# A change to a kernel

A Trainium2 kernel in Tile for eight cores. Each change is traced through the code before it is run; then its result is given, and at the end why.

## The inputs

From the reference program:

~~~python
kernel_name = 'mk_macaron_d1_jaxref_r8_a60bdd'
~~~

The reference program's inputs, by name, type and shape, before any split over the cores:

~~~text
L0_attn_x: bfloat16 [1, 2048, 128]
L0_attn_wq: bfloat16 [128, 128]
L0_attn_w_down: bfloat16 [128, 64]
L0_attn_wk_up: bfloat16 [64, 128]
L0_attn_wv_up: bfloat16 [64, 128]
L0_attn_wo: bfloat16 [128, 128]
L0_ffn_in_proj_w: bfloat16 [384, 128]
L0_ffn_in_proj_b: bfloat16 [384]
L0_ffn_out_proj_w: bfloat16 [128, 128]
L0_ffn_out_proj_b: bfloat16 [128]
L0_ffn_ln1_g: bfloat16 [128]
L0_ffn_ln1_b: bfloat16 [128]
L0_ffn_ln2_g: bfloat16 [128]
L0_ffn_ln2_b: bfloat16 [128]
L0_ffn_wg: bfloat16 [128, 8]
L0_ffn_w1: bfloat16 [8, 128, 512]
L0_ffn_b1: bfloat16 [8, 512]
L0_ffn_w2: bfloat16 [8, 512, 128]
L0_ffn_b2: bfloat16 [8, 128]
~~~

## The kernel

This version passes the check below. Parts that the changes do not touch are left out, as marked.

~~~python
import numpy as np
import ml_dtypes
import concourse.bass as bass
from concourse import mybir
from contextlib import ExitStack
BF = mybir.dt.bfloat16
F32 = mybir.dt.float32
U32 = mybir.dt.uint32
ALU = mybir.AluOpType
AF = mybir.ActivationFunctionType
ALL = [list(range(8))]
CORES = ("core_a", "core_b", "hbm")
LIMIT = 64.0
SCALE = float(1.0 / np.sqrt(np.float32(8.0)))
def input_shard_spec():
    return {
        "L0_ffn_w1": (CORES, None, None),
        "L0_ffn_w2": (CORES, None, None),
        "L0_ffn_b1": (CORES, None),
        "L0_ffn_b2": (CORES, None),
    }
def _shared_table():
    p = np.arange(128)
    ident = np.eye(128)
    center = np.eye(128) - 1.0 / 128
    both = []
    for j in (p % 4, p // 2 % 4):
        both.append(((j[:, None] == j[None]) & (p[:, None] < p[None])).astype(float))
        both.append((j[:, None] == np.arange(4)[None]).astype(float))
    perm = np.zeros((128, 128))
    perm[p, p // 8 * 8 + p % 4 * 2 + p // 4 % 2] = 1
    head = (p[:, None] // 8 % 8 == np.arange(8)[None]).astype(float)
    iota = np.tile(np.arange(8.0), (128, 1))
    return np.concatenate([ident, center, both[0], both[2], perm, both[1], both[3], head, iota], 1).astype(np.float32)
def _core_table():
    p = np.arange(128)
    inv = 1.0 / 10000.0 ** (np.arange(0, 8, 2, dtype=np.float32) / 8)
    freq = inv[(p % 8) // 2]
    out = np.zeros((8, 128, 896), np.float32)
    for c in range(8):
        for a in range(2):
            tok = ((4 * a + p % 4) * 256 + 32 * c + p // 4).astype(np.float32)
            ang = (tok[None] * freq[:, None]).astype(np.float32)
            out[c, :, a * 256 : a * 256 + 128] = np.cos(ang)
            out[c, :, a * 256 + 128 : a * 256 + 256] = np.sin(ang)
        out[c, 0, 512:640] = np.where(p // 16 > c, -1e30, 0.0)
        out[c, 64, 512:640] = out[c, 0, 512:640]
        for f, jj in enumerate((p % 4, p // 2 % 4)):
            for r in range(8):
                for j in range(4):
                    out[c, r * 4 + j, 640 + 128 * f : 768 + 128 * f] = (j < jj) | ((j == jj) & (r < c))
    return out
def kernel(tc, ins, outs):
    nc = tc.nc
    I = {k.replace("L0_ffn_", "").replace("L0_attn_", "a_"): v for k, v in ins.items()}
    out = outs[0]
    bf = ml_dtypes.bfloat16
    shared_d = nc.inline_tensor(_shared_table().astype(bf), name="shared_tab")
    core_d = nc.inline_tensor(_core_table().astype(bf), name="core_tab")
    E = mybir.EngineType
    with ExitStack() as es:
        es.enter_context(tc.manual_schedule(engines={E.PE, E.Activation, E.DVE, E.Pool}))
        wp = es.enter_context(tc.sbuf_pool(name="wp", bufs=1))
        sp = es.enter_context(tc.sbuf_pool(name="sp", bufs=2))
        pp = es.enter_context(tc.sbuf_pool(name="pp", bufs=10))
        early = es.enter_context(ExitStack())
        psP = early.enter_context(tc.psum_pool(name="psP", bufs=7))
        psW = early.enter_context(tc.psum_pool(name="psW", bufs=1))
        psS = psA = psM = None
        def W(shape, dt=BF, name=None):
            return wp.tile(shape, dt, name=name)
        def M(dt=F32, wide=True):
            n = 512 if dt == F32 else 1024
            if psS is None:
                return psP.tile([128, n], dt, name="p", tag="p")
            if wide:
                return psS.tile([128, 2 * n], dt, name="S", tag="S")
            return psM.tile([128, n], dt, name="m", tag="m")
        sh0, sh = W([128, 256], BF, "sh0"), W([128, 408], BF, "sh")
        nc.scalar.dma_start(out=sh0[:], in_=shared_d[:, 0:256])
        ident, center, perm = sh0[:, 0:128], sh0[:, 128:256], sh[:, 256:384]
        before = sh[:, 0:128], sh[:, 128:256]
        page = sh[:, 384:388], sh[:, 388:392]
        head, iota = sh[:, 392:400], sh[:, 400:408]
        wv_s, ow_s = W([128, 128], BF, "wv_s"), W([128, 128], BF, "ow_s")
        nc.scalar.dma_start(out=ow_s[:], in_=I["out_proj_w"][:, :])
        nc.scalar.dma_start(out=wv_s[:], in_=I["in_proj_w"][256:384, :])
        nc.scalar.dma_start(out=sh[:], in_=shared_d[:, 256:664])
        w1_s, w2_s = W([128, 512], BF, "w1_s"), W([128, 4, 128], BF, "w2_s")
        nc.scalar.preload_act_table_set("natural_log_exp_and_others")
        pid = nc.sync.partition_id()
        xv = I["a_x"][0].rearrange("(a j r i) d -> r a i j d", a=2, r=8, i=32)
        x_in = []
        for a in range(2):
            t = W([128, 128], BF, f"x{a}")
            nc.sync.dma_start(out=t[:], in_=xv[bass.ds(pid, 1), a])
            x_in.append(t)
            if a == 0:
                nc.sync.dma_start(out=w1_s[:], in_=I["w1"][0])
                nc.sync.dma_start(out=w2_s[:], in_=I["w2"][0].rearrange("(f p) k -> p f k", p=128))
        ct = W([128, 896], BF, "ct")
        nc.sync.dma_start(out=ct[:], in_=core_d[bass.ds(pid, 1)].rearrange("o p f -> (o p) f"))
        maskK, prior = ct[:, 512:640], (ct[:, 640:768], ct[:, 768:896])
        rowsO, rowsG, rowsB = (W([128, 128], BF, "rows" + n) for n in "OGB")
        for t in (rowsO, rowsG, rowsB):
            nc.vector.memset(t[:], 0.0)
        nc.gpsimd.dma_start(out=rowsO[0:1, :], in_=I["in_proj_b"][256:384].unsqueeze(0))
        nc.gpsimd.dma_start(out=rowsO[1:2, :], in_=I["out_proj_b"][:].unsqueeze(0))
        nc.gpsimd.dma_start(out=rowsG[0:1, :], in_=I["ln1_g"][:].unsqueeze(0))
        nc.gpsimd.dma_start(out=rowsG[1:2, :], in_=I["ln1_b"][:].unsqueeze(0))
        nc.gpsimd.dma_start(out=rowsB[0:4, :], in_=I["b1"][0].rearrange("(f p) -> f p", p=128))
        nc.gpsimd.dma_start(out=rowsB[4:5, :], in_=I["b2"][:, :])
        nc.gpsimd.dma_start(out=rowsB[5:6, :], in_=I["ln2_g"][:].unsqueeze(0))
        nc.gpsimd.dma_start(out=rowsB[6:7, :], in_=I["ln2_b"][:].unsqueeze(0))
        eps = W([128, 1], F32, "eps")
        nc.vector.memset(eps[:], 1e-5)
        mhalf = W([128, 1], F32, "mhalf")
        nc.vector.memset(mhalf[:], -0.5)
        warm_s = W([128, 512], BF, "warm_s")
        nc.vector.memset(warm_s[:], 0.0)
        ones = W([128, 128], BF, "ones")
        nc.vector.memset(ones[:], 1.0)
        onesH = W([128, 4, 32], BF, "onesH")
        nc.vector.memset(onesH[:], 0.0)
        for hh in range(4):
            nc.vector.memset(onesH[:, hh, 8 * hh : 8 * hh + 8], 1.0)
        wg_s = W([128, 8], BF, "wg_s")
        nc.sync.dma_start(out=wg_s[:], in_=I["wg"][:, :])
        wq_s, wd_s = W([128, 128], BF, "wq_s"), W([128, 64], BF, "wd_s")
        wkv_s, wo_s = W([64, 2, 128], BF, "wkv_s"), W([128, 128], BF, "wo_s")
        nc.sync.dma_start(out=wd_s[:], in_=I["a_w_down"][:, :])
        nc.sync.dma_start(out=wkv_s[:, 0, :], in_=I["a_wk_up"][:, :])
        nc.sync.dma_start(out=wkv_s[:, 1, :], in_=I["a_wv_up"][:, :])
        nc.sync.dma_start(out=wq_s[:], in_=I["a_wq"][:, :])
        nc.sync.dma_start(out=wo_s[:], in_=I["a_wo"][:, :])
        W12all = W([128, 8, 128], BF, "W12all")
        b12all = W([128, 128], BF, "b12all")
        Call = [[W([128, 8], BF, f"C{f}{a}") for a in range(2)] for f in range(2)]
        Kall = [W([128, 8, 128], BF, f"K{a}") for a in range(2)]
        Vall = [W([128, 8, 128], BF, f"V{a}") for a in range(2)]
        Fall = [W([64, 8, 2, 128], BF, f"F{a}") for a in range(3)]
        nc.gpsimd.memset(b12all[:].bitcast(F32), 0.0)
        for f in range(2):
            for a in range(2):
                nc.vector.memset(Call[f][a][:], 0.0)
        ohT = [[W([128, 128], BF, f"ohT{f}{a}") for a in range(2)] for f in range(2)]
        for f in range(2):
            for a in range(2):
                nc.gpsimd.memset(ohT[f][a][:].bitcast(F32), 0.0)
        Bnd = W([128, 8, 4], BF, "Bnd")
        Call2 = [[None, None], [W([128, 8], BF, f"D{a}") for a in range(2)]]
        Fall2 = [W([64, 8, 2, 128], BF, f"H{a}") for a in range(2)]
        for a in range(2):
            nc.vector.memset(Call2[1][a][:], 0.0)
        shared_outs = [W12all, b12all, *Call[0], *Call[1], *Kall, *Vall, *Fall, Bnd, *Call2[1], *Fall2]
        cc = es.enter_context(
            tc.collective(replica_groups=ALL, shared_outs=[t[:] for t in shared_outs], sems=len(shared_outs))
        )
        sem_of = {id(t): cc.sems[n] for n, t in enumerate(shared_outs)}
        def gather(dst, src, pattern, to=None, **kw):
            s = sem_of[id(dst)]
            inc = 0
            for t, f in zip(to or [dst[:]], src if isinstance(src, list) else [src]):
                inc += cc.remote_dma_broadcast_einops(t, f, remote_sem=s, repeat=pattern, **kw)
            cc.wait_inc(s, inc, acquire=[dst[:]])
# ... lines 166 to 172 left out
        MC = W([128, 264], F32, "MC")
# ... lines 174 to 181 left out
        LT = W([128, 16], F32, "LT")
# ... lines 183 to 186 left out
        def row(rows, n):
            return ident[:, n : n + 1].to_broadcast([128, 128]), rows[:]
        w12, w12r, b12 = W([128, 128], BF, "w12"), W([128, 128], BF, "w12r"), W([1, 128], BF, "b12")
        colb = W([128, 1], BF, "colb")
# ... lines 191 to 194 left out
        def fold():
# ... lines 196 to 200 left out
            G = W([128, 128], F32, "G")
# ... lines 202 to 225 left out
        def logitw():
# ... lines 227 to 233 left out
            wgg = W([128, 8], F32, "wgg")
            nc.vector.tensor_scalar(wgg[:], wg_s[:], g1c, None, op0=ALU.mult)
            yield
            wgc_p = M()
# ... lines 238 to 303 left out
        def moments(src, nm):
            s6 = sp.tile([128, 6], F32, name="s6")
            nc.vector.bn_stats(s6[:], src)
            mv = sp.tile([128, 2], F32, name="mv" + nm)
            nc.vector.bn_aggr(mv[:], s6[:])
            return mv
        def rsqrt(mv, nm, pool):
            r = sp.tile([128, 1], F32, name="r" + nm)
            if pool:
                nc.gpsimd.tensor_tensor(r[:], mv[:, 1:2], eps[:], op=ALU.add)
                nc.gpsimd.tensor_tensor(r[:], r[:], mhalf[:], op=ALU.pow)
            else:
                nc.scalar.activation(r[:], mv[:, 1:2], AF.Ln, bias=eps[:])
                nc.scalar.activation(r[:], r[:], AF.Exp, scale=-0.5)
            return r[:]
        def ffn(f, a, xin, dst, shadow, pool):
            def m(dt=F32):
                return M(dt, wide=not shadow)
            def rstd(mv, nm, bit):
                return rsqrt(mv, nm, pool & bit)
            def copy(o, i):
                if shadow and f:
                    nc.vector.tensor_copy(o, i)
                else:
                    nc.scalar.copy(o, i)
            if f == 0:
                xT_p = m(BF)
                nc.tensor.transpose(xT_p[:, 0:128], xin, ident)
                xT = sp.tile([128, 128], F32, name="xT")
# ... lines 333 to 339 left out
                nc.tensor.matmul(z[:, 0:128], xT[:], M1[:, 0:128], start=True, stop=True)
            else:
                On = xin
                at_p, z = m(), None
                nc.tensor.matmul(at_p[:, 0:128], perm32[:], x1[a][:], start=True, stop=False)
                yield
# ... lines 346 to 357 left out
            u = sp.tile([128, 128], F32, name="u")
            nc.vector.scalar_tensor_tensor(u[:], z[:, 0:128], r0, (biasC if f else biasbc)[:], op0=ALU.mult, op1=ALU.add)
            yield 0
            ul = sp.tile([128, 8], F32, name="ul")
            lgs = sp.tile([128, 8], F32, name="lgs")
            n1b = sp.tile([128, 128], BF, name="n1b")
            n1 = sp.tile([128, 128], F32, name="n1")
            def router_u():
                nc.vector.scalar_tensor_tensor(ul[:], z[:, 128:136], r0, LT[:, 0:8], op0=ALU.mult, op1=ALU.add)
            def router():
                nc.vector.scalar_tensor_tensor(lgs[:], ul[:], r1, LT[:, 8:16], op0=ALU.mult, op1=ALU.add)
# ... lines 369 to 390 left out
            mx = sp.tile([128, 8], F32, name="mx")
            nc.vector.max(mx[:], lgs[:])
            yield 0
            ix = sp.tile([128, 8], U32, name="ix")
            nc.vector.max_index(ix[:], mx[:], lgs[:])
            yield
            yTb = sp.tile([128, 128], BF, name="yTb")
            nc.vector.tensor_copy(yTb[:], nT_p[:, 0:128])
            yield 0
            oh = sp.tile([128, 8], BF, name="oh")
            nc.vector.tensor_tensor(oh[:], iota32[:], ix[:, 0:1].to_broadcast([128, 8]), op=ALU.is_equal)
            nmx = sp.tile([128, 1], F32, name="nmx")
            nc.vector.tensor_scalar(nmx[:], mx[:, 0:1], -1.0, None, op0=ALU.mult)
            if not shadow:
                oh32 = sp.tile([128, 8], F32, name="oh32")
                nc.vector.tensor_tensor(oh32[:], iota32[:], ix[:, 0:1].to_broadcast([128, 8]), op=ALU.is_equal)
            yield
            def experts(h, P):
                nc.tensor.matmul(P, yTb[:], W12all[:, 4 * h : 4 * h + 4, :].rearrange("p e k -> p (e k)"), start=True, stop=True)
            cnt = M(wide=False)
            nc.tensor.matmul(cnt[0:4, 0:8], page[f], oh[:], start=True, stop=True)
            cs = sp.tile([4, 8], BF, name="cs")
# ... lines 413 to 418 left out
            if not shadow:
                P = []
                for h in range(2):
                    P.append(m()[:, 0:512])
                    experts(h, P[h])
                    yield 0
                P = [t.rearrange("p (e k) -> p e k", e=4) for t in P]
            pm = [sp.tile([128, 4, 128], BF, name=f"pm{h}") for h in range(2)]
            def chosen(h, P):
                nc.vector.tensor_tensor(
                    pm[h][:], P, oh[:, 4 * h : 4 * h + 4].unsqueeze(2).to_broadcast([128, 4, 128]), op=ALU.mult
                )
# ... lines 431 to 436 left out
            ex = sp.tile([128, 8], F32, name="ex")
            es_ = sp.tile([128, 1], F32, name="es_")
# ... lines 439 to 442 left out
            y1 = sp.tile([128, 128], F32, name="y1")
            nc.gpsimd.tensor_tensor(y1[:], n1[:], g1b, op=ALU.mult)
            nc.gpsimd.tensor_tensor(y1[:], y1[:], b1b, op=ALU.add)
            xb = sp.tile([128, 128], F32, name="xb")
            nc.gpsimd.tensor_tensor(xb[:], xin, b2h, op=ALU.add)
            gate = sp.tile([128, 1], F32, name="gate")
            nc.vector.reciprocal(gate[:], es_[:])
            og = sp.tile([128, 8], F32, name="og")
            nc.vector.tensor_tensor(og[:], oh[:], gate[:].to_broadcast([128, 8]), op=ALU.mult)
            yield
            if shadow:
                for h in range(2):
                    P = m()
# ... lines 456 to 463 left out
            if shadow:
                yield
                osel = sp.tile([128, 128], F32, name="osel")
                nc.vector.tensor_copy(osel[:], osel_p[:, 0:128])
                osel = osel[:]
            else:
                osel = osel_p[:, 0:128]
            yield
# ... lines 472 to 477 left out
            kj = sp.tile([128, 8], F32, name="kj")
            gk = sp.tile([128, 1], F32, name="gk")
            nc.vector.scalar_tensor_tensor(kj[:], loc[:, 0:8], 256.0, og[:], op0=ALU.is_lt, op1=ALU.mult, accum_out=gk[:])
            yield 0
            u2 = sp.tile([128, 128], F32, name="u2")
# ... lines 483 to 489 left out
            t = sp.tile([128, 128], F32, name="t")
# ... lines 491 to 494 left out
        def closing(a, On, dst, Call, unlag=lambda n, to=None: None):
            f = 1
            new = lambda shape, nm, dt=F32: sp.tile(shape, dt, name=nm)
# ... lines 498 to 500 left out
            pre = psM.tile([128, 4, 128], F32, name="m", tag="m")
# ... lines 502 to 506 left out
            raw = psA.tile([128, 4, 128], F32, name="acc", tag="acc")
# ... lines 508 to 511 left out
            def rs(var, nm, scale=1.0):
                r = new([128, 1], nm)
                nc.scalar.activation(r[:], var, AF.Ln, bias=eps[:], scale=scale)
                nc.scalar.activation(r[:], r[:], AF.Exp, scale=-0.5)
                return r[:]
            junk, ss = new([128, 128], "junk"), new([128, 2], "ss")
            nc.scalar.activation(junk[:], at[:, 0:128], AF.Square, accum_out=ss[:, 0:1])
            r0 = rs(ss[:, 0:1], "r0", 1 / 128)
            nc.scalar.copy(x2[a][:], raw)
            u, sq, ul = new([128, 128], "u"), new([128, 128], "sq"), new([128, 8], "ul")
            nc.vector.scalar_tensor_tensor(u[:], z[:, 0:128], r0, biasC[:], op0=ALU.mult, op1=ALU.add)
            nc.vector.scalar_tensor_tensor(ul[:], z[:, 128:136], r0, LT[:, 0:8], op0=ALU.mult, op1=ALU.add)
            nc.vector.scalar_tensor_tensor(sq[:], u[:], 1 / 128, u[:], op0=ALU.mult, op1=ALU.mult, accum_out=ss[:, 1:2])
            uT_p = M()
            nc.tensor.transpose(uT_p[:, 0:128], u[:], ident32[:])
            unlag(1, pre)
            r1, s1 = new([128, 1], "r1"), new([128, 1], "s1")
            nc.scalar.activation(s1[:], ss[:, 1:2], AF.Ln, bias=eps[:])
            nc.scalar.activation(r1[:], s1[:], AF.Exp, scale=-0.5)
            nc.scalar.activation(s1[:], s1[:], AF.Exp, scale=0.5)
            r1, s1 = r1[:], s1[:]
            ug, y1, xb = new([128, 128], "ug"), new([128, 128], "y1"), new([128, 128], "xb")
            nc.gpsimd.tensor_tensor(ug[:], u[:], g1b, op=ALU.mult)
            nc.gpsimd.tensor_tensor(y1[:], ug[:], r1.to_broadcast([128, 128]), op=ALU.mult)
            nc.gpsimd.tensor_tensor(y1[:], y1[:], b1b, op=ALU.add)
            nc.gpsimd.tensor_tensor(xb[:], x2[a][:], b2h, op=ALU.add)
            uTb = new([128, 128], "uTb", BF)
            nc.vector.tensor_copy(uTb[:], uT_p[:, 0:128])
            P = []
            for h in range(2):
                P.append(M()[:, 0:512])
                nc.tensor.matmul(
                    P[h], uTb[:], W12all[:, 4 * h : 4 * h + 4, :].rearrange("p e k -> p (e k)"), start=True, stop=True
                )
            P = [t.rearrange("p (e k) -> p e k", e=4) for t in P]
            lgs, mx, ix, nmx = new([128, 8], "lgs"), new([128, 8], "mx"), new([128, 8], "ix", U32), new([128, 1], "nmx")
            oh, oh32, ohs = new([128, 8], "oh", BF), new([128, 8], "oh32"), new([128, 8], "ohs", BF)
            nc.vector.scalar_tensor_tensor(lgs[:], ul[:], r1, LT[:, 8:16], op0=ALU.mult, op1=ALU.add)
            nc.vector.max(mx[:], lgs[:])
            nc.vector.max_index(ix[:], mx[:], lgs[:])
            nc.vector.tensor_scalar(nmx[:], mx[:, 0:1], -1.0, None, op0=ALU.mult)
            nc.vector.tensor_tensor(oh[:], iota32[:], ix[:, 0:1].to_broadcast([128, 8]), op=ALU.is_equal)
            nc.vector.tensor_tensor(oh32[:], iota32[:], ix[:, 0:1].to_broadcast([128, 8]), op=ALU.is_equal)
            nc.vector.tensor_scalar(ohs[:], oh32[:], s1, None, op0=ALU.mult)
            cnt = M(wide=False)
            nc.tensor.matmul(cnt[0:4, 0:8], page[f], oh[:], start=True, stop=True)
            cs = new([4, 8], "cs", BF)
            nc.vector.tensor_copy(cs[:], cnt[0:4, 0:8])
            gather(Call[a], cs[:], "R p f -> S (R p) f", to=[Call[a][0:32]])
            ohT_p = psA.tile([128, 4, 128], F32, name="acc", tag="acc")
            nc.tensor.matmul(ohT_p[0:8, 0, :], ohs[:], ident, start=True, stop=True)
            mvB = moments(y1[:], "B")
            pm0, pm1, pm2 = new([128, 4, 128], "pm0", BF), new([128, 128], "pm1", BF), new([128, 3, 128], "pm2", BF)
            for e in range(3):
                nc.scalar.mul(pm2[:, e, :], P[1][:, 1 + e, :], oh32[:, 5 + e : 6 + e])
                if e == 1:
                    nc.scalar.copy(ohT[f][a][0:8, :], ohT_p[0:8, 0, :])
            nc.vector.tensor_tensor(pm0[:], P[0], oh[:, 0:4].unsqueeze(2).to_broadcast([128, 4, 128]), op=ALU.mult)
            nc.vector.tensor_scalar(pm1[:], P[1][:, 0, :], oh32[:, 4:5], None, op0=ALU.mult)
            osel = M()[:, 0:128]
            nc.tensor.matmul(osel, ident, pm0[:, 0, :], start=True, stop=False)
            nc.tensor.matmul(osel, ohT[f][a][:], b12all[:], start=False, stop=False)
            for t in (pm0[:, 1, :], pm0[:, 2, :], pm0[:, 3, :], pm2[:, 0, :], pm2[:, 1, :], pm2[:, 2, :]):
                nc.tensor.matmul(osel, ident, t, start=False, stop=False)
            nc.tensor.matmul(osel, ident, pm1[:], start=False, stop=True)
            ex, es_, gate = new([128, 8], "ex"), new([128, 1], "es_"), new([128, 1], "gate")
            nc.scalar.activation(ex[:], lgs[:], AF.Exp, bias=nmx[:], accum_out=es_[:])
            rB = rs(mvB[:, 1:2], "rB")
            t, d = [new([128, 128], f"t{n}") for n in "AB"], [new([128, 128], f"d{n}") for n in "AB"]
            nc.vector.scalar_tensor_tensor(t[1][:], y1[:], mvB[:, 0:1], g2h, op0=ALU.subtract, op1=ALU.mult)
            nc.vector.tensor_tensor(es_[:], s1, es_[:], op=ALU.mult)
            nc.vector.reciprocal(gate[:], es_[:])
            loc = M(wide=False)
            nc.tensor.matmul(loc[:, 0:8], before[f], oh[:], start=True, stop=False)
            if a == 1:
                nc.tensor.matmul(loc[:, 0:8], ones[:], Call[0][:], start=False, stop=False)
            nc.tensor.matmul(loc[:, 0:8], prior[f], Call[a][:], start=False, stop=True)
            uA = new([128, 128], "uA")
            nc.vector.scalar_tensor_tensor(uA[:], osel, gate[:], y1[:], op0=ALU.mult, op1=ALU.add)
            mvA = moments(uA[:], "A")
            rA = rs(mvA[:, 1:2], "rA")
            nc.vector.tensor_scalar(t[1][:], t[1][:], rB, None, op0=ALU.mult)
            nc.vector.scalar_tensor_tensor(t[0][:], uA[:], mvA[:, 0:1], g2h, op0=ALU.subtract, op1=ALU.mult)
            nc.gpsimd.tensor_tensor(d[1][:], t[1][:], xb[:], op=ALU.add)
            kj, keep = new([128, 8], "kj"), new([128, 1], "keep")
            nc.vector.scalar_tensor_tensor(kj[:], loc[:, 0:8], 256.0, oh[:], op0=ALU.is_lt, op1=ALU.mult, accum_out=keep[:])
            nc.vector.scalar_tensor_tensor(d[0][:], t[0][:], rA, t[1][:], op0=ALU.mult, op1=ALU.subtract)
            nc.vector.scalar_tensor_tensor(dst, d[0][:], keep[:], d[1][:], op0=ALU.mult, op1=ALU.add)
            yield
        x1 = [W([128, 128], F32, f"x1{a}") for a in range(2)]
        x2 = [W([128, 128], F32, f"x2{a}") for a in range(2)]
        x1T = [W([128, 128], F32, f"x1T{a}") for a in range(2)]
        wo32, woMC = W([128, 128], F32, "wo32"), W([128, 264], F32, "woMC")
        biasC = W([128, 128], F32, "biasC")
        M1c, woC, woM1 = MC[:, 128:264], woMC[:, 0:128], woMC[:, 128:264]
        y3 = [W([128, 128], BF, f"y3{a}") for a in range(2)]
        kxs = [W([128, 128], BF, f"kx{a}") for a in range(2)]
        qxs = [W([128, 4, 32], BF, f"qx{a}") for a in range(2)]
        def qkv(a):
            xT_p = M()
            nc.tensor.transpose(xT_p[:, 0:128], x1[a][:], ident32[:])
            yield 0
            mv3 = moments(x1[a][:], "3")
            yield 0
            xnT = sp.tile([128, 128], BF, name="xnT")
            nc.vector.tensor_copy(xnT[:], xT_p[:, 0:128])
            yield
            r3 = rsqrt(mv3, "3", False)
            yield
            k_p, q_p = M(), M()
            for w in range(4):
                nc.tensor.matmul((k_p, q_p)[w // 2][:, w % 2 * 128 : w % 2 * 128 + 128], wqk[:, w, :], xnT[:], start=True, stop=True)
            v_p = M()
            nc.tensor.matmul(v_p[:, 0:128], xnT[:], wvv[:], start=True, stop=True)
            yield
            r3_p = M()
            nc.tensor.matmul(r3_p[:, 0:128], r3.to_broadcast([128, 128]), ident32[:], start=True, stop=True)
            r3row = r3_p[:, 0:128]
            yield
            cs_ = ct[:, a * 256 : a * 256 + 256]
            abk, ksum = sp.tile([128, 256], F32, name="abk"), sp.tile([128, 128], F32, name="ksum")
            nc.vector.tensor_tensor(abk[:], k_p[:, 0:256], cs_, op=ALU.mult)
            nc.vector.tensor_tensor(ksum[:], abk[:, 0:128], abk[:, 128:256], op=ALU.add)
            yield 0
            kx = kxs[a]
            nc.vector.tensor_tensor(kx[:], r3row, ksum[:], op=ALU.mult)
            gather(Kall[a], kx[:], "R p t -> S p R t")
            yield 0
            abq, qsum = sp.tile([128, 256], F32, name="abq"), sp.tile([128, 128], F32, name="qsum")
            nc.vector.tensor_tensor(abq[:], q_p[:, 0:256], cs_, op=ALU.mult)
            nc.vector.tensor_tensor(qsum[:], abq[:, 0:128], abq[:, 128:256], op=ALU.add)
            qx = qxs[a]
            perm = lambda ap: ap.rearrange("p (i j) -> p j i", j=4)
            nc.vector.tensor_tensor(qx[:], perm(r3row), perm(qsum[:]), op=ALU.mult)
            yield
            v = sp.tile([128, 128], BF, name="v")
            nc.scalar.mul(v[:], v_p[:, 0:128], r3)
            gather(Vall[a], v[:], "R (i jh) f -> S (R i) jh f", sizes={"jh": 8, "i": 16})
            for gl in range(2):
                yield 0
                if gl and a == 0:
                    for hh in range(4):
                        nc.scalar.mul(Qf[a][:, 1, hh, :], qx[:].rearrange("p j i -> p (j i)"), head32[:, 4 + hh : 5 + hh])
                    continue
                nc.vector.tensor_tensor(
                    Qf[a][:, gl, :, :],
                    qx[:].rearrange("p j i -> p (j i)").unsqueeze(1).to_broadcast([128, 4, 128]),
                    head[:, 4 * gl : 4 * gl + 4].unsqueeze(2).to_broadcast([128, 4, 128]),
                    op=ALU.mult,
                )
            yield
            flat = Vp[a][:].rearrange("p x g h c -> p (x g) (h c)")
            vsrc = Vall[a][:].rearrange("p x (g c) -> p (x g) c", g=4)
            for hh in range(4):
                nc.vector.tensor_copy(flat[:, :, 40 * hh : 40 * hh + 8], vsrc[:, :, 8 * hh : 8 * hh + 8])
            yield
        def plan(a):
            blocks = [(b, j, h) for b in range(a + 1) for j in range(4) for h in range(2)]
            units, two = [], []
            for blk in blocks:
                b, j, h = blk
                nj = 4 - j if b == a else 4
                if nj >= 3:
                    units.append(([(blk, 0), (blk, 2)], nj * 128, 1, []))
                    units.append(([(blk, 1), (blk, 3)], nj * 128, 1, [blk]))
                    if len(units) == 4:
                        units[1], units[2] = units[2], units[1]
                elif nj == 2:
                    units.append(([(blk, g) for g in (0, 1, 2, 3)], 256, 2, [blk]))
                else:
                    two.append(blk)
                    if len(two) == 2:
                        units.append(([(bk, g) for g in range(4) for bk in two], 128, 4, list(two)))
            return blocks, units
        def attend(tiles, fill, ended, negmax=None):
            work = []
            for a in tiles:
                blocks, units = plan(a)
                work += [(a, n, blocks, u) for n, u in enumerate(units)]
            where, accs = {}, {}
            def qk(a, n, unit):
                pieces, cols, per, _ = unit
                S = psS.tile([128, 2, 512], F32, name="S", tag="S")
                half = len(pieces) // 2
                for step in range(2):
                    for q0 in range(half):
                        for q in (q0, q0 + half):
                            blk, g = pieces[q]
                            b, j, h = blk
                            diag = b == a
                            if step and not diag:
                                continue
                            rows = slice(0, 64) if g < 2 else slice(64, 128)
                            dst = S[:, q // per, (q % per) * cols : (q % per) * cols + cols]
                            if step == 0:
                                nc.tensor.matmul(
                                    dst,
                                    Kall[b][rows].rearrange("p r (i x) -> p (r i) x", x=8)[:, :, 4 * h + j],
                                    Qf[a][rows, g % 2, :, 32 * (j if diag else 0) : 128],
                                    start=q % per == 0,
                                    stop=not diag and not negmax,
                                    skip_group_check=True,
                                )
                                for jq in range(j if diag else 0, 4) if negmax else ():
                                    c0 = 32 * (jq - (j if diag else 0))
                                    nc.tensor.matmul(
                                        dst.rearrange("p (h c) -> p h c", h=4)[:, :, c0 : c0 + 32],
                                        ident32[0:16, 4 * jq + g : 4 * jq + g + 1].to_broadcast([16, 128]),
                                        negmax[a][0:16, :].rearrange("p (h c) -> p h c", h=4),
                                        start=False,
                                        stop=not diag and jq == 3,
                                        skip_group_check=True,
                                    )
                            else:
                                nc.tensor.matmul(
                                    dst.rearrange("p (h c) -> p h c", h=4)[:, :, 0:32],
# ... lines 728 to 733 left out
                P = pp.tile([128, 2, 512], BF, name="P")
# ... lines 735 to 737 left out
            def pv(a, blk, blocks):
                b, j, h = blk
                first = a not in accs
                if first:
                    accs[a] = psA.tile([128, 4, 128], F32, name="acc", tag="acc")
                j0 = j if b == a else 0
                for which in (1, 0):
                    for hh in range(4):
                        for g in range(4):
                            src = where[(a, blk, g)].rearrange("p (h c) -> p h c", h=4)[:, hh, :]
                            lhsT = Vp[b][:, 4 * h + j, g, hh, :] if which == 0 else onesH[:, hh, :]
                            nc.tensor.matmul(
                                accs[a][32 * g : 32 * g + 32, which, 32 * j0 : 128],
# ... lines 751 to 768 left out
        def normalized(a, acc):
            On = sp.tile([128, 128], F32, name="On")
            R = sp.tile([128, 128], F32, name="R")
            if a == 0:
                nc.vector.reciprocal(R[:], acc[:, 1, :])
            else:
                nc.scalar.activation(R[:], acc[:, 1, :], AF.Ln)
                nc.scalar.activation(R[:], R[:], AF.Exp, scale=-1.0)
            nc.vector.tensor_tensor(
                On[:].rearrange("p (i j two) -> p j i two", j=4, two=2),
                acc[:, 0, :].rearrange("p (j i two) -> p j i two", j=4, two=2),
                R[:].rearrange("p (j i two) -> p j i two", j=4, two=2),
                op=ALU.mult,
            )
            return On[:]
        def later():
            woT_p = M(BF, False)
            nc.tensor.transpose(woT_p[:, 0:128], wo_s[:], ident)
            woT = W([128, 128], F32, "woT")
            nc.vector.tensor_copy(woT[:], woT_p[:, 0:128])
            nc.gpsimd.tensor_copy(wo32[:], wo_s[:])
            yield
            for a in range(2):
                t = M(wide=False)
                nc.tensor.matmul(t[:, 0:128], x1[a][:], perm32[:], start=True, stop=True)
                nc.vector.tensor_copy(x1T[a][:], t[:, 0:128])
                yield
            c_p = M(wide=False)
            nc.tensor.matmul(c_p[:, 0:128], M1T[:], center32, start=True, stop=True)
            nc.tensor.matmul(c_p[:, 128:256], bc[:].to_broadcast([128, 128]), center32, start=True, stop=True)
            nc.vector.tensor_copy(MC[:, 128:256], c_p[:, 0:128])
            nc.vector.tensor_copy(MC[:, 256:264], M1[:, 128:136])
            nc.vector.tensor_copy(biasC[:], c_p[:, 128:256])
            yield
            w_p = M(wide=False)
            nc.tensor.matmul(w_p[:, 0:264], woT[:], MC[:], start=True, stop=True)
            nc.vector.tensor_copy(woMC[:], w_p[:, 0:264])
            yield
        def bounds():
            bnd = W([128, 4], BF, "bnd")
            heads = W([128, 16], F32, "heads")
            nc.vector.memset(heads[:], 0.0)
            for n in range(2):
                nc.vector.tensor_copy(heads[64 * n : 64 * n + 64, 8 * n : 8 * n + 8], head32[64 * n : 64 * n + 64])
            for n, t in enumerate((qxs[0][:].rearrange("p j i -> p (j i)"), kxs[0][:], qxs[1][:].rearrange("p j i -> p (j i)"), kxs[1][:])):
                nc.vector.tensor_reduce(bnd[:, n : n + 1], t, op=ALU.max, apply_absolute_value=True, axis=mybir.AxisListType.X)
            gather(Bnd, bnd[:], "R p c -> S p R c")
            yield
            top = W([128, 4], F32, "top")
            nc.vector.tensor_reduce(top[:], Bnd[:].rearrange("p r c -> p c r"), op=ALU.max, axis=mybir.AxisListType.X)
            both = W([128, 2], F32, "both")
            nc.vector.tensor_tensor(both[:], top[:, 0:2], top[:, 2:4], op=ALU.max)
            prod = W([128, 1], F32, "prod")
            nc.vector.tensor_tensor(prod[:], both[:, 0:1], both[:, 1:2], op=ALU.mult)
            yield
            b_p = M(wide=False)
            nc.tensor.matmul(b_p[0:1, 0:16], prod[:], heads[:], start=True, stop=True)
            yield
            worst = W([1, 1], F32, "worst")
            nc.vector.tensor_reduce(worst[:], b_p[0:1, 0:16], op=ALU.max, axis=mybir.AxisListType.X)
            nc.vector.tensor_scalar(unsafe[:], worst[:], LIMIT / SCALE, None, op0=ALU.is_gt)
            yield
        def rowmax(a):
            top = sp.tile([128, 2, 16], F32, name="rowtop")
            for j in range(4):
                for g in range(4):
                    rows = slice(0, 64) if g < 2 else slice(64, 128)
                    qc = sp.tile([128, 4, 32], BF, name="qc")
                    nc.vector.tensor_copy(qc[rows], Qf[a][rows, g % 2, :, 32 * j : 32 * j + 32])
                    q = qc[rows].rearrange("p h i -> p (h i)")
                    for b in range(a + 1):
                        S = M()
                        if b < a:
                            for h in range(2):
                                nc.tensor.matmul(
                                    S[:, 512 * h : 512 * h + 512], q, Kall[b][rows, 4 * h : 4 * h + 4, :], start=True, stop=True
                                )
                            n = 1024
                        else:
                            n = 256 * (j + 1)
                            for jj in range(j + 1):
                                for h in range(2):
                                    c = 256 * jj + 128 * h
                                    keys = Kall[b][rows].rearrange("p r (i x) -> p (r i) x", x=8)[:, :, 4 * h + jj]
                                    nc.tensor.matmul(S[:, c : c + 128], q, keys, start=True, stop=jj < j)
                                    if jj == j:
                                        nc.tensor.matmul(S[:, c : c + 128], ones[rows], maskK[rows], start=False, stop=True)
                        nc.vector.tensor_reduce(top[:, b, 4 * j + g : 4 * j + g + 1], S[:, 0:n], op=ALU.max, axis=mybir.AxisListType.X)
            if a:
                nc.vector.tensor_tensor(top[:, 0, :], top[:, 0, :], top[:, 1, :], op=ALU.max)
            neg = sp.tile([128, 16], F32, name="neg")
            nc.vector.tensor_scalar(neg[:], top[:, 0, :], -1.0, None, op0=ALU.mult)
            n_p = M(wide=False)
            nc.tensor.transpose(n_p[0:16, 0:128], neg[:], ident32[:])
            negT = sp.tile([16, 128], F32, name=f"negT{a}")
            nc.vector.tensor_copy(negT[:], n_p[0:16, 0:128])
            return negT
        unsafe = W([1, 1], mybir.dt.int32, "unsafe")
        def finish(a):
            ov = out[0].rearrange("(a j r i two) d -> a i j r (two d)", a=2, r=8, i=16, two=2)[a]
            if a == 0:
                gather(Fall[0], y3[0][:], "R (ij two) f -> S ij R two f", sizes={"two": 2})
                nc.sync.dma_start(out=ov, in_=Fall[0][:].rearrange("p r two d -> p r (two d)"))
                return
            for h, eng in ((0, nc.sync), (1, nc.scalar)):
                F = Fall[1 + h]
                gather(F, y3[1][64 * h : 64 * h + 64], "R (ij two) f -> S ij R two f", to=[F[32 * h : 32 * h + 32]], sizes={"two": 2})
            for h, eng in ((0, nc.sync), (1, nc.scalar)):
                F = Fall[1 + h]
                eng.dma_start(out=ov[8 * h : 8 * h + 8], in_=F[32 * h : 32 * h + 32].rearrange("p r two d -> p r (two d)"))
        def run(gen):
            for _ in gen:
                pass
        def chain(*gens):
            for g in gens:
                yield from g
        def zipped(g0, g1, lead):
            n = 0
            for _ in g0:
                n += 1
                if n > lead:
                    next(g1, None)
        scratch = []
        def warm(n, cols=512, to=None):
            if not (scratch or to):
                scratch.append((psA or psW).tile([128, 4, 128], F32, name="acc", tag="acc"))
            for _ in range(n):
                nc.tensor.matmul(
                    (to or scratch[0])[:].rearrange("p a b -> p (a b)")[:, 0:cols], ones[:], warm_s[:, 0:cols], start=True, stop=True
                )
        first = chain(ffn(0, 0, x_in[0][:], x1[0][:], False, 0), qkv(0))
        second = chain(ffn(0, 1, x_in[1][:], x1[1][:], False, 0), qkv(1))
        steps = {"a": first, "b": second, "f": fold(), "l": logitw(), "e": expert(), "r": biases(), "k": kweights()}
        def go(order):
            for ch in order:
                if ch.isdigit():
                    warm(int(ch))
                elif ch != " ":
                    next(steps[ch])
        go(
            "5faafafafbefbbalabfbelbablababaaararkbraraakbabbbabarababbabaabbbaababaaaababka2aaaababbaaaababaabb5bb"
            "bbbbbbbbbabb3"
        )
        assert all(next(g, None) is None for g in steps.values())
        scratch.clear()
        early.close()
        psA, psM, psS = (
            es.enter_context(tc.psum_pool(name=n, bufs=b, reuse_waits="tile")) for n, b in (("psA", 1), ("psM", 1), ("psS", 3))
        )
        beside = chain(later(), bounds())
        On = {}
        tail = closing(1, lambda: On[1], y3[1][:], Call[1], lambda n, to: warm(n, to=to))
        def ended(a, acc):
            nonlocal beside
            if a == 1:
                next(tail)
            On[a] = normalized(a, acc)
            if a == 0:
                beside = chain(beside, iter((None,)), ffn(1, 0, lambda: On[0], y3[0][:], True, 3))
        def coarse(g):
            while next(g, None) == 0:
                pass
        attend((0, 1), lambda m: m > 3 and coarse(beside), ended)
        run(beside)
        finish(0)
        run(tail)
        finish(1)
        flag = nc.values_load(unsafe[:], min_val=0, max_val=1)
        with tc.If(flag > 0):
            neg = [rowmax(a) for a in range(2)]
            again = {}
            def ended2(a, acc):
                again[a] = normalized(a, acc)
            attend((0, 1), lambda m: None, ended2, neg)
            for a in range(2):
                run(closing(a, lambda: again[a], y3[a][:], Call2[1]))
                gather(Fall2[a], y3[a][:], "R (ij two) f -> S ij R two f", sizes={"two": 2})
                ov = out[0].rearrange("(a j r i two) d -> a i j r (two d)", a=2, r=8, i=16, two=2)[a]
                nc.sync.dma_start(out=ov, in_=Fall2[a][:].rearrange("p r two d -> p r (two d)"))
~~~

## The check

Each version is built for the chip and then run in the instruction-level simulator with its race detector on. The run must end, and the outputs must be finite and agree with the reference within bounds. A version can fail by a data race, a semaphore race, a deadlock, NaN or inf, wrong values, a read of memory that it has not written, or a refusal by the build. The simulator fills memory that was never written with NaN and refuses most reads of bytes that still belong to an earlier tile. Tile gives a tile its slot at its first write; tiles of one tag take their slots in the order in which the code first writes them, while other ready work may be reordered; a deadlock over slots is found when the kernel is built. The race detector takes semaphore waits and drains, with what follows from them, as order. Queue order serves between TensorE's matmuls and transposes, except in the row-tile case below; on another engine it does not order a compute instruction's write after an earlier compute instruction's read, whatever the distance. It also counts as data races, when nothing orders them, two engines on one PSUM bank and 32-partition quadrant, reads included; two matmuls from different row tiles of one tiling mode into one bank and quadrant; and two Pool instructions in which different Q7 cores both read or both write the same 16 partitions, the cores being counted from each operand's start partition. A wait on an engine's compute instruction covers its earlier compute instructions. Most reads of SBUF or PSUM bytes last written under another tensor's name are refused, padding included.

## Change 1, to the kernel above

~~~diff
--- before.py
+++ after.py
@@ -63,10 +63,10 @@
         wp = es.enter_context(tc.sbuf_pool(name="wp", bufs=1))
         sp = es.enter_context(tc.sbuf_pool(name="sp", bufs=2))
         pp = es.enter_context(tc.sbuf_pool(name="pp", bufs=10))
+        psA, psM = (es.enter_context(tc.psum_pool(name=n, bufs=1)) for n in ("psA", "psM"))
         early = es.enter_context(ExitStack())
-        psP = early.enter_context(tc.psum_pool(name="psP", bufs=7))
-        psW = early.enter_context(tc.psum_pool(name="psW", bufs=1))
-        psS = psA = psM = None
+        psP = early.enter_context(tc.psum_pool(name="psP", bufs=6))
+        psS = None
         def W(shape, dt=BF, name=None):
             return wp.tile(shape, dt, name=name)
         def M(dt=F32, wide=True):
@@ -618,13 +618,15 @@
             yield
             r3 = rsqrt(mv3, "3", False)
             yield
-            k_p, q_p = M(), M()
+            if a:
+                late = psM.tile([128, 512], F32, name="m", tag="m"), psA.tile([128, 4, 128], F32, name="acc", tag="acc")
+                k_p, q_p, v_p, r3_p = late[0][:, 0:256], late[0][:, 256:512], late[1][:, 0, :], late[1][:, 1, :]
+            else:
+                k_p, q_p, v_p, r3_p = M(), M(), M(), M()
             for w in range(4):
                 nc.tensor.matmul((k_p, q_p)[w // 2][:, w % 2 * 128 : w % 2 * 128 + 128], wqk[:, w, :], xnT[:], start=True, stop=True)
-            v_p = M()
             nc.tensor.matmul(v_p[:, 0:128], xnT[:], wvv[:], start=True, stop=True)
             yield
-            r3_p = M()
             nc.tensor.matmul(r3_p[:, 0:128], r3.to_broadcast([128, 128]), ident32[:], start=True, stop=True)
             r3row = r3_p[:, 0:128]
             yield
@@ -891,7 +893,7 @@
         scratch = []
         def warm(n, cols=512, to=None):
             if not (scratch or to):
-                scratch.append((psA or psW).tile([128, 4, 128], F32, name="acc", tag="acc"))
+                scratch.append(psA.tile([128, 4, 128], F32, name="acc", tag="acc"))
             for _ in range(n):
                 nc.tensor.matmul(
                     (to or scratch[0])[:].rearrange("p a b -> p (a b)")[:, 0:cols], ones[:], warm_s[:, 0:cols], start=True, stop=True
@@ -906,15 +908,13 @@
                 elif ch != " ":
                     next(steps[ch])
         go(
-            "5faafafafbefbbalabfbelbablababaaararkbraraakbabbbabarababbabaabbbaababaaaababka2aaaababbaaaababaabb5bb"
-            "bbbbbbbbbabb3"
+            "5f1aafaf1afbebafblbafbelrabb1la1abakababrraaararb1akbbababaabba1bab1babbaababaaabak2babba2abaaa1abaaaa"
+            "babab5babbb1babbbbbbbb3"
         )
         assert all(next(g, None) is None for g in steps.values())
         scratch.clear()
         early.close()
-        psA, psM, psS = (
-            es.enter_context(tc.psum_pool(name=n, bufs=b, reuse_waits="tile")) for n, b in (("psA", 1), ("psM", 1), ("psS", 3))
-        )
+        psS = es.enter_context(tc.psum_pool(name="psS", bufs=3, reuse_waits="tile"))
         beside = chain(later(), bounds())
         On = {}
         tail = closing(1, lambda: On[1], y3[1][:], Call[1], lambda n, to: warm(n, to=to))
~~~

### Trace

1. Hunks in order.
 - Pools: `psA` and `psM`, one buffer each, now open before `early`; `psP` drops from 7 to 6 buffers and `psW` goes.
 - `qkv`: for `a == 1`, k and q share a `psM` tile (tag "m"), and v and r3 share a `psA` tile (tag "acc"). For `a == 0` there are still four `M()` tiles, now named in one line.
 - `warm`: scratch comes from `psA`, tag "acc".
 - `go`: a new order string.
 - After `early.close()`: only `psS` is opened, with 3 buffers.

2. PSUM space. Early phase: `psA` [128, 4, 128] F32 is 2048 bytes, one bank; `psM` [128, 512] F32 is one bank; `psP` is six banks. That makes 8 of 8. Later phase: `psS` tiles are [128, 1024] F32, two banks each, so three take 6, plus `psA` and `psM`: 8. It fits.

3. Names. `M()` tests `psS is None` and returns a `psP` tile while early, so `psM` existing sooner does not change its branch. `psS` is assigned in `kernel` and read by closure, so the later assignment is seen. Nothing is unbound.

4. Shapes in `qkv(1)`. `k_p = late[0][:, 0:256]`, and w = 0, 1 write columns 0:128 and 128:256; w = 2, 3 write the same columns of `late[0][:, 256:512]`. `v_p` and `r3_p` are [128, 128] slices, and `[:, 0:128]` covers each. The readers `k_p[:, 0:256]` and `q_p[:, 0:256]` match. No width is exceeded.

5. Do four `start=True` matmuls in one bank harm each other? The Trainium skill states that the first matmul of a group clears written bits over the bank and quadrants, not data. Each of these is a complete group with `stop=True`, on disjoint columns, and none adds afterwards. The data stands. `r3_p` likewise leaves `v_p`'s values alone.

6. Bank sharing between engines. PE writes `r3_p` into the bank of `v_p`; `nc.scalar.mul(v[:], v_p[:, 0:128], r3)` comes later in the code than both matmuls, and VectorE reads `r3row` from that bank too. Tile serializes same-bank pairs of two engines within a tensor, and here both slices belong to one tile. So these accesses get their waits.

7. Is the order string the right length? The old string has 46 b and 46 a. In the new one, b numbers 1 to 30 are in the first literal; the second, `babab5babbb1babbbbbbbb3`, gives b31, b32, b33, then `5`, b34, b35, b36, b37, then `1`, b38, an a, b39 to b46, then `3`. That is 46 b again, so the generator is stepped as often as before. `next(steps[ch])` has no default, so step 46 still stops at a yield.

8. Where does v get written? After the v matmul, `qkv` yields after v (1), after r3_p (2), after ksum (3), after kx (4), after qx (5), at gl = 0 (6), at gl = 1 (7), after the loop (8), after `Vp` (9). With b46 resting on yield 9, the segment that writes k, q and v is b38, and `r3_p` is b39. Parts of `ffn` are left out, but they lie before `qkv` in the chain, so counting from the end does not need them. Could b46 stop earlier? The final assert advances only one more segment, so even then v is written well before the closing `3`, or the remaining `qkv` code would never be emitted.

9. Tag "acc" now. `warm` takes a tile only `if not (scratch or to)`. The first character `5` runs `warm(5)`: scratch is empty, so acc tile 0 is made and its first matmul takes the only `psA` slot. Next, `1` after `5f` finds `scratch` non-empty and writes acc tile 0 again. A middle call, `k2`, does the same. `5` after b33 and `1` before b38 do the same. `scratch.clear()` appears only after `go` returns.

10. Then b38: `late[1] = psA.tile(..., tag="acc")`, acc tile 1, first written by `nc.tensor.matmul(v_p[:, 0:128], ...)`. With `bufs=1` that matmul needs the slot that acc tile 0 holds. Is acc tile 0 finished there? A tile's release depends on all of its accessors, not only those traced so far. The last character, `3`, runs `warm(3)`, with `scratch[0]` still acc tile 0: three more matmuls into it, after b38 to b46.

11. Can PE run those three matmuls first? They need only `ones` and `warm_s`, so no data stops it. But PE is among the engines of `tc.manual_schedule(engines={E.PE, ...})`, so its instructions keep the order in which the code writes them. Also, the Trainium skill says matmuls start and complete in program order and only weight loads are pulled ahead. So the v matmul waits for the release of acc tile 0, that release waits for the last `warm(3)`, and `warm(3)` stands behind the v matmul on PE. This is a cycle, on every schedule that keeps PE's order.

12. Was it closed before the change? There, scratch sat in `psW`, a pool with no other user, and v and r3 were `psP` tiles; the final `3` held nothing that `qkv` wanted.

13. Tag "m" for comparison: `late[0]` is the first tile of `psM`, since early `M(wide=False)` goes to `psP`. Its last readers are the VectorE products in b40 and b42, and the next "m" tile comes after `early.close()`. No cycle there.

14. `psP` with six buffers: `qkv(0)` still holds four `M()` tiles while `ffn(0, 1)` runs, now all named at once. A slot goes out at first write, so naming early changes nothing. Whether six suffice everywhere depends on left-out lines of ffn, fold, logitw, expert, biases and kweights; this is not decided here.

15. Weighing: the space, shapes and bank sharing of the new tiles hold. The one-slot "acc" tag is asked for a second tile while the first still has a use later on the same in-order queue. This needs no particular timing and should be met when slots are allotted at build. The forecast is a deadlock over the `psA` slot; the remaining doubt is whether the builder lets that last warm-up move ahead.

Verdict before the run: it deadlocks (chance of passing: 6 in 100).

### Result

The version deadlocked.

~~~text
concourse.bass_interp.DeadlockException: Deadlock detected!
Tile acc_637 (needed by I-642, InstMatmult from kernel.py::628) is waiting for a slot of tag 'acc' (without tag= or offset=, a tile's tag is its name) of pool 'psA' (bufs=1); all of that tag's slots are held by acc_255.
If the tiles on a line above must be live at the same time, raise bufs= for their tag or give some of them another tag.
Core 0, ins I-647, InstMatmult from kernel.py::630 deadlocked waiting for instruction I-642, InstMatmult from kernel.py::628 to start in instruction I-647
Core 0, ins I-652, InstTensorTensor from kernel.py::639 deadlocked waiting for instruction I-647, InstMatmult from kernel.py::630 to complete in instruction I-652
Core 0, ins I-652, InstTensorTensor from kernel.py::639 deadlocked waiting for instruction I-642, InstMatmult from kernel.py::628 to complete in instruction I-652
Core 0, ins I-653, InstRemoteDMABroadcastHostgenTriggerAnt from kernel.py::164 deadlocked waiting for instruction I-652, InstTensorTensor from kernel.py::639 to complete in instruction I-653
Core 0, ins I-654, InstRemoteWaitInc from kernel.py::165 deadlocked waiting for instruction I-653, InstRemoteDMABroadcastHostgenTriggerAnt from kernel.py::164 to complete in instruction I-654
Core 0, ins I-657, InstTensorTensor from kernel.py::643 deadlocked waiting for instruction I-652, InstTensorTensor from kernel.py::639 to start in instruction I-657
Core 0, ins I-658, InstTensorTensor from kernel.py::644 deadlocked waiting for instruction I-657, InstTensorTensor from kernel.py::643 to complete in instruction I-658
Core 0, ins I-659, InstTensorTensor from kernel.py::647 deadlocked waiting for instruction I-658, InstTensorTensor from kernel.py::644 to complete in instruction I-659
Core 0, ins I-659, InstTensorTensor from kernel.py::647 deadlocked waiting for instruction I-642, InstMatmult from kernel.py::628 to complete in instruction I-659
Core 0, ins I-659, InstTensorTensor from concourse/kern
~~~

## Trying a fix

Steps 9 to 11 found it: `acc_637` is `late[1]`, I-642 its v matmul, and `acc_255` the scratch tile kept alive by the final `3`. A repair can end scratch's life before `late`; clearing the list there keeps the one-buffer pools and the warm-ups.

~~~diff
--- before.py
+++ after.py
@@ -620,4 +620,5 @@
             yield
             if a:
+                scratch.clear()
                 late = psM.tile([128, 512], F32, name="m", tag="m"), psA.tile([128, 4, 128], F32, name="acc", tag="acc")
                 k_p, q_p, v_p, r3_p = late[0][:, 0:256], late[0][:, 256:512], late[1][:, 0, :], late[1][:, 1, :]
~~~

The old scratch tile now ends with the `1` before b38, so the v matmul can take its slot. The final `3` makes a third acc tile, which waits for the readers of v and r3; all stand earlier in the code and need nothing after it. PSUM stays at eight banks. The remaining risk is a fault hidden behind the deadlock, such as the dropped `reuse_waits` on `psA` and `psM`. Chance of passing: 86 in 100.

The patched version passed the check.

The run confirms that ending the first scratch tile before `late` clears the deadlock and that nothing hidden behind it fails the check, the dropped `reuse_waits` included; the patched version was not run on a chip. The patch cures the fault for the check. All fourteen warm-up calls of the order string that the code makes by digit stay in place, but the closing `3` must now wait for the readers of v and r3.

## Why change 1 failed

A slot goes to the next tile of its tag only after every accessor of the tile that holds it, those later in the code included. With one buffer, an accessor that stands behind the next tile's first write on an engine kept in code order closes a cycle. This rests on the message and the stated slot handling. Before the change, `psW` held the early scratch tile alone, so the same closing `3` was harmless.

On a chip. The build stops while the instructions are being ordered, so no program exists and nothing reaches a chip.

The trace in hindsight. The forecast of a deadlock was right, and steps 9 to 11 decided it. Step 8 puts the v matmul at the 38th b if the 46th rests on the last yield; the printed code has nine yields from there to the end, but it does not show on which yield the 46th rests. The cycle does not turn on this, since by step 8 the v matmul stands before the closing `3` either way. Step 11 took from the call's name that `manual_schedule` keeps PE in code order; the result bears this out and closes the doubt at the end of step 15. Step 14 left open whether six `psP` buffers suffice, because of left-out lines; the patched version keeps six and passes. Step 13's "m" tile also stays there.

To carry over. When a change lets new tiles share a one-buffer tag with a long-lived scratch tile, find the scratch tile's last use in the code: if it comes after the new tile's first write on an engine whose order is fixed, the slot cannot be handed over.
